# A change to a kernel

A Trainium2 kernel in Tile for eight cores. Each change is traced through the code before it is run; then its result is given, and at the end why.

## The inputs

The reference program's inputs, by name, type and shape, before any split over the cores:

~~~text
x: bfloat16 [8, 512, 32, 32]
L0_conv_norm_w: bfloat16 [512]
L0_conv_norm_b: bfloat16 [512]
L0_conv_qkv_w: bfloat16 [1536, 512]
L0_conv_qkv_b: bfloat16 [1536]
L0_conv_proj_w: bfloat16 [512, 512]
L0_conv_proj_b: bfloat16 [512]
L1_conv_gn_gamma: bfloat16 [512]
L1_conv_gn_beta: bfloat16 [512]
L1_conv_wq: bfloat16 [512, 512]
L1_conv_bq: bfloat16 [512]
L1_conv_wk: bfloat16 [512, 512]
L1_conv_bk: bfloat16 [512]
L1_conv_wv: bfloat16 [512, 512]
L1_conv_bv: bfloat16 [512]
L1_conv_wo: bfloat16 [512, 512]
L1_conv_bo: bfloat16 [512]
~~~

## The kernel

This version passes the check below.

~~~python
import math
from concourse import mybir
from concourse.libnrt import PhysicalAddress, get_dma_mask_from_physical, logical_to_physical_core_id
AF = mybir.ActivationFunctionType
ALU = mybir.AluOpType
BF = mybir.dt.bfloat16
F32 = mybir.dt.float32
AX = mybir.AxisListType
C = 512
N = 1024
CT = 4
NH = 8
HD = 64
MT = N // 128
def input_shard_spec():
    return {"x": (("core_a", "core_b", "hbm"), None, None, None)}
def _select(nc, t, ncol, base, step, mult, op, fill):
    nc.gpsimd.affine_select(
        out=t, in_=t, compare_op=op, fill=fill, base=base, pattern=[[step, ncol]], channel_multiplier=mult
    )
def kernel(tc, ins, outs):
    nc = tc.nc
    out = outs[0]
    x_d = ins["x"][0].rearrange("(t p) h w -> p t (h w)", p=128)
    outv = out.rearrange("b (t p) h w -> b p t (h w)", p=128)
    mm = nc.tensor.matmul
    V, A, G, S = nc.vector, nc.scalar, nc.gpsimd, nc.sync
    keep = tc.sbuf_pool(name="keep", bufs=1)
    psum = tc.psum_pool(name="psum", bufs=1)
    with keep as kp, psum as pp:
        def ring(dt=F32, shape=(128, 2, 512)):
            return pp.tile(list(shape), dt, name="r", tag="r", bufs=3)
        def small():
            return pp.tile([128, 16], F32, name="oS", tag=("oA", "oB")[next(tog) % 2], bufs=1)
        tog = iter(range(100000))
        x = kp.tile([128, CT, N], BF, name="x")
        y = kp.tile([128, CT, N], BF, name="y")
        kk = kp.tile([128, CT, N], BF, name="kk")
        vv = kp.tile([128, MT, C], BF, name="vv")
        yz = kp.tile([128, CT, N], BF, name="yz")
        AT = kp.tile([128, CT, C], BF, name="AT")
        WovT = kp.tile([128, CT, C], BF, name="WovT")
        wpT = kp.tile([128, CT, C], BF, name="wpT")
        vnames = [
            ("L0_conv_norm_w", 4), ("L0_conv_norm_b", 4), ("L0_conv_qkv_b", 12), ("L0_conv_proj_b", 4),
            ("L1_conv_gn_gamma", 4), ("L1_conv_gn_beta", 4), ("L1_conv_bq", 4), ("L1_conv_bv", 4), ("L1_conv_bo", 4),
        ]
        nv = sum(n for _, n in vnames)
        vraw = kp.tile([nv, 128], BF, name="vraw")
        vec = kp.tile([128, nv], BF, name="vec")
        vecf = kp.tile([128, nv], F32, name="vecf")
        ident = kp.tile([128, 128], BF, name="ident")
        grp = kp.tile([128, 128], F32, name="grp")
        ones = kp.tile([128, 128], BF, name="ones")
        onesf = kp.tile([128, 128], F32, name="onesf")
        def sm(name, shape, dt=F32):
            return kp.tile([128] + list(shape), dt, name=name)
        offs = {}
        o = 0
        for nm, n in vnames:
            offs[nm] = o
            o += n
        def col(nm, t, n=1, f=True):
            return (vecf if f else vec)[:, offs[nm] + t:offs[nm] + t + n]
        with tc.sbuf_pool(name="l0", bufs=1) as lp, tc.manual_schedule(engines={mybir.EngineType.PE}):
            h = lp.tile([128, CT, N], BF, name="h")
            q = lp.tile([128, CT, N], BF, name="q")
            k = lp.tile([128, CT, N], BF, name="k")
            va = lp.tile([128, MT, NH, HD + 1], BF, name="va")
            wT = lp.tile([128, CT, 3 * C], BF, name="wT")
            wk = lp.tile([128, CT, C], BF, name="wk")
            wq = lp.tile([128, CT, C], BF, name="wq")
            wv = lp.tile([128, CT, C], BF, name="wv")
            woT = lp.tile([128, CT, C], BF, name="woT")
            wqT = lp.tile([128, CT, C], BF, name="wqT")
            wvT = lp.tile([128, CT, C], BF, name="wvT")
            wk_d = ins["L1_conv_wk"].rearrange("(t p) c -> p t c", p=128)
            wq_d = ins["L1_conv_wq"].rearrange("(t p) c -> p t c", p=128)
            S.dma_start(out=wk[:, 0:2, :], in_=wk_d[:, 0:2, :])
            S.dma_start(out=wq[:, 0:2, :], in_=wq_d[:, 0:2, :])
            A.dma_start(out=wk[:, 2:4, :], in_=wk_d[:, 2:4, :])
            A.dma_start(out=wq[:, 2:4, :], in_=wq_d[:, 2:4, :])
            for t in range(CT):
                S.dma_start(out=x[:, t, :], in_=x_d[:, t, :])
            for nm, n in vnames:
                G.dma_start(out=vraw[offs[nm]:offs[nm] + n, :], in_=ins[nm].rearrange("(t p) -> t p", p=128))
            wqkv = ins["L0_conv_qkv_w"]
            for part in range(3):
                for t in range(CT):
                    S.dma_start_transpose(
                        out=wT[:, t, part * C:(part + 1) * C],
                        in_=wqkv[part * C:(part + 1) * C, t * 128:(t + 1) * 128],
                    )
            S.dma_start(out=wv[:], in_=ins["L1_conv_wv"].rearrange("(t p) c -> p t c", p=128))
            for nm, dst in (("L1_conv_wo", woT), ("L0_conv_proj_w", wpT), ("L1_conv_wq", wqT), ("L1_conv_wv", wvT)):
                for t in range(CT):
                    S.dma_start_transpose(out=dst[:, t, :], in_=ins[nm][:, t * 128:(t + 1) * 128])
            G.memset(ident[:], 1.0)
            _select(nc, ident[:], 128, 0, -1, 1, ALU.is_equal, 0.0)
            G.memset(grp[:], 1.0 / 16.0)
            for g in range(8):
                sl = grp[:, g * 16:(g + 1) * 16]
                _select(nc, sl, 16, -16 * g, 0, 1, ALU.is_ge, 0.0)
                _select(nc, sl, 16, 16 * g + 15, 0, -1, ALU.is_ge, 0.0)
            G.memset(ones[:], 1.0)
            G.memset(onesf[:], 1.0)
            G.memset(va[:, :, :, HD:HD + 1], 1.0)
            mhalf = kp.tile([128, 8], F32, name="mhalf")
            G.memset(mhalf[:], -0.5)
            psa = [ring(), ring()]
            for ot in range(CT):
                for ct in range(CT):
                    mm(psa[ct // 2][:, ct % 2, :], lhsT=wk[:, ot, ct * 128:(ct + 1) * 128], rhs=wq[:, ot, :], start=ot == 0, stop=ot == CT - 1)
            pt = pp.tile([128, nv], BF, name="pt", tag="oA", bufs=1)
            nc.tensor.transpose(pt[:], vraw[:], ident[0:nv, 0:nv])
            V.tensor_copy(vec[:], pt[:])
            V.tensor_copy(vecf[:], pt[:])
            for ct in range(CT):
                A.activation(AT[:, ct, :], psa[ct // 2][:, ct % 2, :], AF.Copy, scale=col("L1_conv_gn_gamma", ct))
            st3 = sm("st3", [CT, 3])
            for t in range(CT):
                bs = lp.tile([128, 2, 6], F32, name="bs", bufs=4)
                for j in range(2):
                    V.bn_stats(bs[:, j, :], x[:, t, j * 512:(j + 1) * 512])
                V.bn_aggr(st3[:, t, 0:2], bs[:].rearrange("p a b -> p (a b)"))
                V.tensor_tensor(st3[:, t, 2:3], st3[:, t, 0:1], st3[:, t, 0:1], ALU.mult)
            pg = small()
            mm(pg[:, 0:12], lhsT=grp[:], rhs=st3[:].rearrange("p a b -> p (a b)"), start=True, stop=True)
            gm = sm("gm", [CT, 3])
            V.tensor_copy(gm[:].rearrange("p a b -> p (a b)"), pg[:, 0:12])
            var = sm("var", [CT])
            V.tensor_tensor(var[:], gm[:, :, 0], gm[:, :, 0], ALU.mult)
            V.tensor_tensor(var[:], gm[:, :, 2], var[:], ALU.subtract)
            V.tensor_tensor(var[:], gm[:, :, 1], var[:], ALU.add)
            V.tensor_scalar(var[:], var[:], 0.0, 1e-5, ALU.max, ALU.add)
            rs = sm("rs", [CT])
            G.tensor_tensor(rs[:], var[:], mhalf[:, 0:CT], ALU.pow)
            sc = sm("sc", [CT])
            sh = sm("sh", [CT])
            V.tensor_tensor(sc[:], rs[:], col("L0_conv_norm_w", 0, 4), ALU.mult)
            V.tensor_tensor(sh[:], gm[:, :, 0], sc[:], ALU.mult)
            V.tensor_tensor(sh[:], col("L0_conv_norm_b", 0, 4), sh[:], ALU.subtract)
            for t in range(CT):
                V.tensor_scalar(h[:, t, :], x[:, t, :], sc[:, t:t + 1], sh[:, t:t + 1], ALU.mult, ALU.add)
            def proj_qk(items):
                ps = ring()
                for i, (is_k, t, ch) in enumerate(items):
                    base = C if is_k else 0
                    for c in range(CT):
                        mm(ps[:, i, :], lhsT=wT[:, c, base + t * 128:base + (t + 1) * 128], rhs=h[:, c, ch * 512:(ch + 1) * 512], start=c == 0, stop=c == CT - 1)
                    if is_k:
                        V.tensor_copy(k[:, t, ch * 512:(ch + 1) * 512], ps[:, i, :])
                    else:
                        V.tensor_scalar(q[:, t, ch * 512:(ch + 1) * 512], ps[:, i, :], col("L0_conv_qkv_b", t), None, ALU.add)
            def proj_v(ms):
                ps = ring()
                for i, m in enumerate(ms):
                    for c in range(CT):
                        mm(ps[:, i, :], lhsT=h[:, c, m * 128:(m + 1) * 128], rhs=wT[:, c, 2 * C:3 * C], start=c == 0, stop=c == CT - 1)
                    V.tensor_copy(va[:, m, :, 0:HD], ps[:, i, :].rearrange("p (a b) -> p a b", b=HD))
            def wov(cts):
                ps = ring()
                for i, ct in enumerate(cts):
                    for ot in range(CT):
                        mm(ps[:, i, :], lhsT=wv[:, ot, ct * 128:(ct + 1) * 128], rhs=woT[:, ot, :], start=ot == 0, stop=ot == CT - 1)
                    V.tensor_scalar(WovT[:, ct, :], ps[:, i, :], col("L1_conv_gn_gamma", ct), None, ALU.mult)
            gb = sm("gb", [CT, 2], BF)
            eq = sm("eq", [CT, 2], BF)
            ev = sm("ev", [CT, 2], BF)
            wu = sm("wu", [CT, 2], BF)
            zz = sm("zz", [CT, 2])
            pbm = sm("pbm", [CT])
            m0 = sm("m0", [1])
            msum = sm("msum", [1])
            def vec_a():
                V.tensor_reduce(msum[:], gm[:, :, 0], AX.X, ALU.add)
                ps = ring()
                mm(ps[:, 0, 0:1], lhsT=onesf[:], rhs=msum[:], start=True, stop=True)
                V.tensor_scalar(m0[:], ps[:, 0, 0:1], 1.0 / C, None, ALU.mult)
                for ct in range(CT):
                    for c in range(CT):
                        mm(ps[:, 1, ct:ct + 1], lhsT=wpT[:, c, ct * 128:(ct + 1) * 128], rhs=col("L0_conv_qkv_b", 8 + c, 1, False), start=(ct == 0 and c == 0), stop=c == CT - 1, skip_group_check=True)
                V.tensor_tensor(pbm[:], ps[:, 1, 0:4], col("L0_conv_proj_b", 0, 4), ALU.add)
                V.tensor_scalar(pbm[:], pbm[:], m0[:], None, ALU.subtract)
            def vec_b():
                V.tensor_copy(gb[:, :, 0], col("L1_conv_gn_gamma", 0, 4, False))
                V.tensor_copy(gb[:, :, 1], col("L1_conv_gn_beta", 0, 4, False))
                ps = ring()
                for i, (dst, wt_, bn) in enumerate(((eq, wqT, "L1_conv_bq"), (ev, wvT, "L1_conv_bv"))):
                    for ot in range(CT):
                        for c in range(CT):
                            mm(ps[:, i, ot * 2:ot * 2 + 2], lhsT=wt_[:, c, ot * 128:(ot + 1) * 128], rhs=gb[:, c, :], start=(c == 0 and ot == 0), stop=c == CT - 1, skip_group_check=True)
                    V.tensor_copy(dst[:, :, 0], ps[:, i, 0:8:2])
                    V.tensor_tensor(dst[:, :, 1], ps[:, i, 1:8:2], col(bn, 0, 4), ALU.add)
            def vec_c():
                ps = ring()
                for i, (wt_, e) in enumerate(((wk, eq), (woT, ev))):
                    for ct in range(CT):
                        for ot in range(CT):
                            mm(ps[:, i, ct * 2:ct * 2 + 2], lhsT=wt_[:, ot, ct * 128:(ct + 1) * 128], rhs=e[:, ot, :], start=(ct == 0 and ot == 0), stop=ot == CT - 1, skip_group_check=True)
                V.tensor_tensor(wu[:], ps[:, 0, 0:8].rearrange("p (a b) -> p a b", b=2), col("L1_conv_gn_gamma", 0, 4).unsqueeze(2).to_broadcast([128, CT, 2]), ALU.mult)
                V.tensor_copy(zz[:].rearrange("p a b -> p (a b)"), ps[:, 1, 0:8])
            on = {}
            oT = {}
            acc = {}
            def qk2(half, p, g):
                pes = []
                ss = [ring(), ring()]
                for i in range(2):
                    m = 2 * g + i
                    for hh in range(2):
                        r = slice(hh * 64, hh * 64 + 64)
                        mm(ss[i][:, hh, :], lhsT=k[r, p, m * 128:(m + 1) * 128], rhs=q[r, p, half * 512:(half + 1) * 512], start=True, stop=True)
                for i in range(2):
                    pe = lp.tile([128, 2, 512], BF, name="pe", bufs=6)
                    A.activation(pe[:], ss[i][:], AF.Exp, scale=1.0 / math.sqrt(HD))
                    pes.append(pe)
                return pes
            def pv2(half, p, g, pes):
                if g == 0:
                    acc[0] = pp.tile([128, 4, HD + 1], F32, name="oA", tag="oA", bufs=1)
                    acc[1] = pp.tile([128, 4, HD + 1], F32, name="oB", tag="oB", bufs=1)
                for i in range(2):
                    m = 2 * g + i
                    for hh in range(2):
                        for nt in range(4):
                            mm(acc[hh][:, nt, :], lhsT=pes[i][:, hh, nt * 128:(nt + 1) * 128], rhs=va[:, m, 2 * p + hh, :],
                               start=(m == 0 and nt == 0), stop=m == MT - 1, skip_group_check=True)
                if g == 3:
                    for hh in range(2):
                        rc = lp.tile([128, 4], F32, name="rc", bufs=4)
                        V.reciprocal(rc[:], acc[hh][:, :, HD])
                        V.tensor_tensor(
                            on[half][:, :, (2 * p + hh) * HD:(2 * p + hh + 1) * HD], acc[hh][:, :, 0:HD],
                            rc[:].unsqueeze(2).to_broadcast([128, 4, HD]), ALU.mult)
            def otr(half, ps_):
                pt = ring(BF, (128, 2, 1024))
                for i, p in enumerate(ps_):
                    for nt in range(4):
                        nc.tensor.transpose(pt[:, i, nt * 128:(nt + 1) * 128], on[half][:, nt, p * 128:(p + 1) * 128], ident[:])
                    V.tensor_copy(oT[half][:, p, :], pt[:, i, 0:512])
            ysum = sm("ysum", [8])
            ysq = sm("ysq", [8])
            def proj_o(half, ts):
                ps = ring()
                for j, t in enumerate(ts):
                    for c in range(CT):
                        mm(ps[:, j, :], lhsT=wpT[:, c, t * 128:(t + 1) * 128], rhs=oT[half][:, c, :], start=c == 0, stop=c == CT - 1)
                    sl = slice(half * 512, (half + 1) * 512)
                    i = half * 4 + t
                    V.scalar_tensor_tensor(y[:, t, sl], ps[:, j, :], pbm[:, t:t + 1], x[:, t, sl], ALU.add, ALU.add, accum_out=ysum[:, i:i + 1])
                    jk = lp.tile([128, 512], BF, name="jk", bufs=2)
                    A.activation(jk[:], y[:, t, sl], AF.Square, accum_out=ysq[:, i:i + 1])
            def l1_k(half, ts):
                sl = slice(half * 512, (half + 1) * 512)
                ps = ring()
                for j, t in enumerate(ts):
                    for c in range(CT):
                        mm(ps[:, j, :], lhsT=AT[:, c, t * 128:(t + 1) * 128], rhs=y[:, c, sl], start=c == 0, stop=c == CT - 1)
                    V.tensor_scalar(kk[:, t, sl], ps[:, j, :], col("L1_conv_gn_gamma", t), None, ALU.mult)
            def l1_v(jts):
                ps = ring()
                for j, jt in enumerate(jts):
                    for c in range(CT):
                        mm(ps[:, j, :], lhsT=y[:, c, jt * 128:(jt + 1) * 128], rhs=WovT[:, c, :], start=c == 0, stop=c == CT - 1)
                A.copy(vv[:, jts[0]:jts[1] + 1, :], ps[:])
            proj_qk([(True, 0, 0), (False, 0, 0)])
            proj_qk([(True, 0, 1)])
            proj_v([0, 1])
            fill = {
                (0, 0, 0): [lambda: proj_v([2, 3])],
                (0, 0, 1): [lambda: proj_v([4, 5])],
                (0, 0, 2): [lambda: proj_v([6, 7]), lambda: proj_qk([(True, 1, 0), (False, 1, 0)])],
                (0, 0, 3): [lambda: proj_qk([(True, 1, 1)])],
                (0, 1, 0): [lambda: proj_qk([(True, 2, 0)])],
                (0, 1, 1): [lambda: proj_qk([(False, 2, 0), (True, 2, 1)])],
                (0, 1, 2): [lambda: proj_qk([(True, 3, 0)])],
                (0, 1, 3): [lambda: proj_qk([(False, 3, 0), (True, 3, 1)])],
                (0, 2, 0): [lambda: proj_qk([(False, 0, 1)])],
                (0, 2, 1): [lambda: proj_qk([(False, 1, 1)])],
                (0, 2, 2): [lambda: proj_qk([(False, 2, 1)])],
                (0, 2, 3): [lambda: proj_qk([(False, 3, 1)])],
                (0, 3, 0): [vec_a, lambda: wov([0])],
                (0, 3, 1): [vec_b, lambda: wov([1])],
                (0, 3, 2): [vec_c, lambda: wov([2])],
                (0, 3, 3): [lambda: wov([3])],
                (1, 0, 1): [lambda: otr(0, [0, 1]), lambda: otr(0, [2, 3])],
                (1, 0, 2): [lambda: proj_o(0, [0])],
                (1, 0, 3): [lambda: proj_o(0, [1])],
                (1, 1, 0): [lambda: proj_o(0, [2])],
                (1, 1, 1): [lambda: proj_o(0, [3])],
                (1, 1, 3): [lambda: l1_k(0, [0])],
                (1, 2, 0): [lambda: l1_k(0, [1])],
                (1, 2, 1): [lambda: l1_k(0, [2])],
                (1, 2, 2): [lambda: l1_k(0, [3])],
                (1, 3, 1): [lambda: otr(1, [0, 1])],
            }
            seq = [(hf, p, g) for hf in range(2) for p in range(4) for g in range(4)]
            prev = None
            for hf in range(2):
                on[hf] = lp.tile([128, 4, C], BF, name="on", bufs=2)
                oT[hf] = lp.tile([128, CT, 512], BF, name="oT", bufs=2)
            for st in seq:
                pes = qk2(*st)
                if prev is not None:
                    pv2(*prev[0], prev[1])
                for f in fill.get(st, []):
                    f()
                prev = (st, pes)
            pv2(*prev[0], prev[1])
            l1_v([0, 1])
            otr(1, [2, 3])
            l1_v([2, 3])
            proj_o(1, [0, 1])
            proj_o(1, [2, 3])
            l1_k(1, [0, 1])
            l1_k(1, [2, 3])
            s2 = sm("s2", [2])
            V.tensor_reduce(s2[:, 0:1], ysum[:], AX.X, ALU.add)
            V.tensor_reduce(s2[:, 1:2], ysq[:], AX.X, ALU.add)
            ps = small()
            mm(ps[:, 0:2], lhsT=onesf[:], rhs=s2[:], start=True, stop=True)
            tot = sm("tot", [2])
            V.tensor_scalar(tot[:], ps[:, 0:2], 1.0 / (C * N), None, ALU.mult)
            l1_v([4, 5])
            l1_v([6, 7])
            v1 = sm("v1", [1])
            V.tensor_tensor(v1[:], tot[:, 0:1], tot[:, 0:1], ALU.mult)
            V.tensor_tensor(v1[:], tot[:, 1:2], v1[:], ALU.subtract)
            V.tensor_scalar(v1[:], v1[:], 0.0, 1e-5, ALU.max, ALU.add)
            rstd = sm("rstd", [1])
            G.tensor_tensor(rstd[:], v1[:], mhalf[:, 0:1], ALU.pow)
            rsc = sm("rsc", [1])
            V.tensor_scalar(rsc[:], rstd[:], 1.0 / math.sqrt(C), None, ALU.mult)
            esc = sm("esc", [1])
            V.tensor_tensor(esc[:], rstd[:], rsc[:], ALU.mult)
            nmr = sm("nmr", [1])
            V.tensor_scalar(nmr[:], tot[:, 0:1], rstd[:], -1.0, ALU.mult, ALU.mult)
            ps = small()
            for jt in range(MT):
                for c in range(CT):
                    mm(ps[:, jt * 2:jt * 2 + 2], lhsT=y[:, c, jt * 128:(jt + 1) * 128], rhs=wu[:, c, :], start=(jt == 0 and c == 0), stop=c == CT - 1, skip_group_check=True)
            kd = sm("kd", [16])
            V.tensor_copy(kd[:], ps[:])
            kb = sm("kb", [MT])
            V.scalar_tensor_tensor(kb[:], kd[:, 0:16:2], nmr[:], kd[:, 1:16:2], ALU.mult, ALU.add)
            V.tensor_scalar(kb[:], kb[:], rsc[:], None, ALU.mult)
            zc = sm("zc", [CT])
            V.scalar_tensor_tensor(zc[:], zz[:, :, 0], nmr[:], zz[:, :, 1], ALU.mult, ALU.add)
            V.scalar_tensor_tensor(zc[:], zc[:], m0[:], col("L1_conv_bo", 0, 4), ALU.add, ALU.add)
            for t in range(CT):
                V.tensor_scalar(yz[:, t, :], y[:, t, :], zc[:, t:t + 1], None, ALU.add)
        WS = [384, 384, 256]
        GR = [2, 2, 1]
        P, SP = mybir.EngineType.Pool, mybir.EngineType.SP
        with tc.sbuf_pool(name="l1", bufs=1, reuse_waits="tile") as lp, tc.manual_schedule(engines={mybir.EngineType.PE}):
            pieces = []
            i0 = 0
            for ch, W in enumerate(WS):
                for t0 in range(0, CT, GR[ch]):
                    pieces.append((ch, i0, W, t0, GR[ch]))
                i0 += W
            res = [lp.tile([128, g, W], BF, name=f"res{i}") for i, (ch, i0, W, t0, g) in enumerate(pieces)]
            every = [lp.tile([128, 8, g * W], BF, name=f"every{i}") for i, (ch, i0, W, t0, g) in enumerate(pieces)]
            rank0 = [list(range(8))]
            p1 = {}
            pa = {}
            R = {}
            def qk(ch):
                W = WS[ch]
                isl = slice(sum(WS[:ch]), sum(WS[:ch]) + W)
                p1[ch] = lp.tile([128, MT, W], BF, name="p1", bufs=2)
                pa[ch] = lp.tile([128, W], F32, name="pa", bufs=2)
                for g in range(4):
                    s = ring()
                    for i in range(2):
                        jt = 2 * g + i
                        for c in range(CT):
                            mm(s[:, i, 0:W], lhsT=kk[:, c, jt * 128:(jt + 1) * 128], rhs=y[:, c, isl], start=c == 0, stop=c == CT - 1)
                    for i in range(2):
                        jt = 2 * g + i
                        A.activation(p1[ch][:, jt, :], s[:, i, 0:W], AF.Exp, scale=esc[:], bias=kb[:, jt:jt + 1])
                        if jt == 1:
                            V.tensor_tensor(pa[ch][:], p1[ch][:, 0, :], p1[ch][:, 1, :], ALU.add)
                        elif jt > 1:
                            V.tensor_tensor(pa[ch][:], pa[ch][:], p1[ch][:, jt, :], ALU.add)
            def denom(ch):
                W = WS[ch]
                accb = lp.tile([128, W], BF, name="accb", bufs=2)
                V.tensor_copy(accb[:], pa[ch][:])
                R[ch] = lp.tile([128, W], F32, name="R", bufs=2)
                ps = pp.tile([128, 16], F32, name="oS", tag="oA", bufs=1)
                for it in range(W // 128):
                    mm(ps[:, it:it + 1], lhsT=accb[:, it * 128:(it + 1) * 128], rhs=ones[:, 0:1], start=it == 0, stop=True, skip_group_check=True)
                rc = lp.tile([128, 4], F32, name="rc1", bufs=2)
                V.reciprocal(rc[:, 0:W // 128], ps[:, 0:W // 128])
                V.tensor_scalar(rc[:, 0:W // 128], rc[:, 0:W // 128], rstd[:], None, ALU.mult)
                dg = lp.tile([128, 4, 128], BF, name="dg", bufs=2)
                for it in range(W // 128):
                    V.tensor_scalar(dg[:, it, :], ident[:], rc[:, it:it + 1], None, ALU.mult)
                return dg
            def bcast(ch, dg):
                W = WS[ch]
                psr = pp.tile([128, 512], F32, name="oR", tag="oB", bufs=1)
                mm(psr[:, 0:W], lhsT=ones[:], rhs=dg[:].rearrange("p a b -> p (a b)")[:, 0:W], start=True, stop=True)
                A.copy(R[ch][:], psr[:, 0:W])
            def pv(ch, ts):
                W = WS[ch]
                i0 = sum(WS[:ch])
                ps = ring()
                for i, t in enumerate(ts):
                    for jt in range(MT):
                        mm(ps[:, i, 0:W], lhsT=vv[:, jt, t * 128:(t + 1) * 128], rhs=p1[ch][:, jt, :], start=jt == 0, stop=jt == MT - 1)
                return ps
            def fin(ch, ps, ts):
                W = WS[ch]
                i0 = sum(WS[:ch])
                for i, t in enumerate(ts):
                    tm = lp.tile([128, W], BF, name="tm", bufs=4)
                    V.tensor_tensor(tm[:], ps[:, i, 0:W], R[ch][:], ALU.mult)
                    j = next(n for n, pc in enumerate(pieces) if pc[0] == ch and pc[3] <= t < pc[3] + pc[4])
                    V.tensor_tensor(res[j][:, t - pieces[j][3], :], tm[:], yz[:, t, i0:i0 + W], ALU.add)
            with tc.collective(replica_groups=rank0, shared_outs=[e[:] for e in every], sems=len(pieces)) as cc:
                def send(j):
                    ch, i0, W, t0, g = pieces[j]
                    for arm in tc.SwitchCoreId([P, SP], n=128):
                        rank = arm.logical % 8
                        if rank:
                            dst = PhysicalAddress.from_phys(logical_to_physical_core_id(arm.logical - rank, arm.node_id_4, trn_type="TRN2"))
                            mask = get_dma_mask_from_physical(arm.pa.phys, dst.phys)
                            engs = [e for e in range(16) if mask >> e & 1][-8:]
                            cc.remote_dma(every[j][:, rank, :], res[j][:].rearrange("p a b -> p (a b)"), remote_sem=cc.sems[j], pid=dst.pnc, routing_id=dst.rid, dma_engine_mask=sum(1 << e for e in engs))
                        else:
                            if j == 0:
                                cc.wait_entry_barrier(synchronizes=[e[:] for e in every])
                            cc.wait_inc(cc.sems[j], 56, acquire=[every[j][:]])
                            for b in range(8):
                                src = res[j][:] if b == 0 else every[j][:, b].rearrange("p (t w) -> p t w", t=g)
                                S.dma_start(out=outv[b][:, t0:t0 + g, i0:i0 + W], in_=src)
                qk(0)
                for ch in range(len(WS)):
                    if ch + 1 < len(WS):
                        qk(ch + 1)
                    dg = denom(ch)
                    ps = pv(ch, [0, 1])
                    bcast(ch, dg)
                    fin(ch, ps, [0, 1])
                    ps = pv(ch, [2, 3])
                    fin(ch, ps, [2, 3])
                    for j, pc in enumerate(pieces):
                        if pc[0] == ch:
                            send(j)
~~~

## The check

Each version is built for the chip and then run in the instruction-level simulator with its race detector on. The run must end, and the outputs must be finite and agree with the reference within bounds. A version can fail by a data race, a semaphore race, a deadlock, NaN or inf, wrong values, a read of memory that it has not written, or a refusal by the build. The simulator fills memory that was never written with NaN and refuses most reads of bytes that still belong to an earlier tile. Tile gives a tile its slot at its first write; tiles of one tag take their slots in the order in which the code first writes them, while other ready work may be reordered; a deadlock over slots is found when the kernel is built.

## Change 1, to the kernel above

~~~diff
--- before.py
+++ after.py
@@ -76,16 +76,16 @@
             wvT = lp.tile([128, CT, C], BF, name="wvT")
             wk_d = ins["L1_conv_wk"].rearrange("(t p) c -> p t c", p=128)
             wq_d = ins["L1_conv_wq"].rearrange("(t p) c -> p t c", p=128)
-            S.dma_start(out=wk[:, 0:2, :], in_=wk_d[:, 0:2, :])
-            S.dma_start(out=wq[:, 0:2, :], in_=wq_d[:, 0:2, :])
-            A.dma_start(out=wk[:, 2:4, :], in_=wk_d[:, 2:4, :])
-            A.dma_start(out=wq[:, 2:4, :], in_=wq_d[:, 2:4, :])
             for t in range(CT):
-                S.dma_start(out=x[:, t, :], in_=x_d[:, t, :])
+                (S, A)[t % 2].dma_start(out=x[:, t, :], in_=x_d[:, t, :])
             for nm, n in vnames:
                 G.dma_start(out=vraw[offs[nm]:offs[nm] + n, :], in_=ins[nm].rearrange("(t p) -> t p", p=128))
+            S.dma_start(out=wk[:, 0:2, :], in_=wk_d[:, 0:2, :])
+            A.dma_start(out=wq[:, 0:2, :], in_=wq_d[:, 0:2, :])
+            S.dma_start(out=wk[:, 2:4, :], in_=wk_d[:, 2:4, :])
+            A.dma_start(out=wq[:, 2:4, :], in_=wq_d[:, 2:4, :])
             wqkv = ins["L0_conv_qkv_w"]
-            for part in range(3):
+            for part in (1, 0, 2):
                 for t in range(CT):
                     S.dma_start_transpose(
                         out=wT[:, t, part * C:(part + 1) * C],
@@ -117,20 +117,25 @@
             V.tensor_copy(vecf[:], pt[:])
             for ct in range(CT):
                 A.activation(AT[:, ct, :], psa[ct // 2][:, ct % 2, :], AF.Copy, scale=col("L1_conv_gn_gamma", ct))
-            st3 = sm("st3", [CT, 3])
-            for t in range(CT):
+            st2 = sm("st2", [CT, 2])
+            for t in (0, 2, 3):
                 bs = lp.tile([128, 2, 6], F32, name="bs", bufs=4)
                 for j in range(2):
                     V.bn_stats(bs[:, j, :], x[:, t, j * 512:(j + 1) * 512])
-                V.bn_aggr(st3[:, t, 0:2], bs[:].rearrange("p a b -> p (a b)"))
-                V.tensor_tensor(st3[:, t, 2:3], st3[:, t, 0:1], st3[:, t, 0:1], ALU.mult)
+                ag = lp.tile([128, 2], F32, name="ag", bufs=4)
+                V.bn_aggr(ag[:], bs[:].rearrange("p a b -> p (a b)"))
+                V.tensor_copy(st2[:, t, 0:1], ag[:, 0:1])
+                V.scalar_tensor_tensor(st2[:, t, 1:2], ag[:, 0:1], ag[:, 0:1], ag[:, 1:2], ALU.mult, ALU.add)
+            jx = lp.tile([128, N], BF, name="jx", bufs=2)
+            A.activation(jx[:], x[:, 1, :], AF.Copy, scale=1.0 / N, accum_out=st2[:, 1, 0:1])
+            jx = lp.tile([128, N], BF, name="jx", bufs=2)
+            A.activation(jx[:], x[:, 1, :], AF.Square, scale=1.0 / math.sqrt(N), accum_out=st2[:, 1, 1:2])
             pg = small()
-            mm(pg[:, 0:12], lhsT=grp[:], rhs=st3[:].rearrange("p a b -> p (a b)"), start=True, stop=True)
-            gm = sm("gm", [CT, 3])
-            V.tensor_copy(gm[:].rearrange("p a b -> p (a b)"), pg[:, 0:12])
+            mm(pg[:, 0:8], lhsT=grp[:], rhs=st2[:].rearrange("p a b -> p (a b)"), start=True, stop=True)
+            gm = sm("gm", [CT, 2])
+            V.tensor_copy(gm[:].rearrange("p a b -> p (a b)"), pg[:, 0:8])
             var = sm("var", [CT])
-            V.tensor_tensor(var[:], gm[:, :, 0], gm[:, :, 0], ALU.mult)
-            V.tensor_tensor(var[:], gm[:, :, 2], var[:], ALU.subtract)
+            V.scalar_tensor_tensor(var[:], gm[:, :, 0], -1.0, gm[:, :, 0], ALU.mult, ALU.mult)
             V.tensor_tensor(var[:], gm[:, :, 1], var[:], ALU.add)
             V.tensor_scalar(var[:], var[:], 0.0, 1e-5, ALU.max, ALU.add)
             rs = sm("rs", [CT])
@@ -142,28 +147,32 @@
             V.tensor_tensor(sh[:], col("L0_conv_norm_b", 0, 4), sh[:], ALU.subtract)
             for t in range(CT):
                 V.tensor_scalar(h[:, t, :], x[:, t, :], sc[:, t:t + 1], sh[:, t:t + 1], ALU.mult, ALU.add)
-            def proj_qk(items):
+            def u_qk(is_k, t, ch):
+                def f(ps):
+                    base = C if is_k else 0
+                    for c in range(CT):
+                        mm(ps, lhsT=wT[:, c, base + t * 128:base + (t + 1) * 128], rhs=h[:, c, ch * 512:(ch + 1) * 512], start=c == 0, stop=c == CT - 1)
+                    if is_k:
+                        V.tensor_copy(k[:, t, ch * 512:(ch + 1) * 512], ps)
+                    else:
+                        V.tensor_scalar(q[:, t, ch * 512:(ch + 1) * 512], ps, col("L0_conv_qkv_b", t), None, ALU.add)
+                return f
+            def u_v(m):
+                def f(ps):
+                    for c in range(CT):
+                        mm(ps, lhsT=h[:, c, m * 128:(m + 1) * 128], rhs=wT[:, c, 2 * C:3 * C], start=c == 0, stop=c == CT - 1)
+                    V.tensor_copy(va[:, m, :, 0:HD], ps.rearrange("p (a b) -> p a b", b=HD))
+                return f
+            def u_wov(ct):
+                def f(ps):
+                    for ot in range(CT):
+                        mm(ps, lhsT=wv[:, ot, ct * 128:(ct + 1) * 128], rhs=woT[:, ot, :], start=ot == 0, stop=ot == CT - 1)
+                    V.tensor_scalar(WovT[:, ct, :], ps, col("L1_conv_gn_gamma", ct), None, ALU.mult)
+                return f
+            def run(*units):
                 ps = ring()
-                for i, (is_k, t, ch) in enumerate(items):
-                    base = C if is_k else 0
-                    for c in range(CT):
-                        mm(ps[:, i, :], lhsT=wT[:, c, base + t * 128:base + (t + 1) * 128], rhs=h[:, c, ch * 512:(ch + 1) * 512], start=c == 0, stop=c == CT - 1)
-                    if is_k:
-                        V.tensor_copy(k[:, t, ch * 512:(ch + 1) * 512], ps[:, i, :])
-                    else:
-                        V.tensor_scalar(q[:, t, ch * 512:(ch + 1) * 512], ps[:, i, :], col("L0_conv_qkv_b", t), None, ALU.add)
-            def proj_v(ms):
-                ps = ring()
-                for i, m in enumerate(ms):
-                    for c in range(CT):
-                        mm(ps[:, i, :], lhsT=h[:, c, m * 128:(m + 1) * 128], rhs=wT[:, c, 2 * C:3 * C], start=c == 0, stop=c == CT - 1)
-                    V.tensor_copy(va[:, m, :, 0:HD], ps[:, i, :].rearrange("p (a b) -> p a b", b=HD))
-            def wov(cts):
-                ps = ring()
-                for i, ct in enumerate(cts):
-                    for ot in range(CT):
-                        mm(ps[:, i, :], lhsT=wv[:, ot, ct * 128:(ct + 1) * 128], rhs=woT[:, ot, :], start=ot == 0, stop=ot == CT - 1)
-                    V.tensor_scalar(WovT[:, ct, :], ps[:, i, :], col("L1_conv_gn_gamma", ct), None, ALU.mult)
+                for i, u in enumerate(units):
+                    u(ps[:, i, :])
             gb = sm("gb", [CT, 2], BF)
             eq = sm("eq", [CT, 2], BF)
             ev = sm("ev", [CT, 2], BF)
@@ -241,59 +250,67 @@
                     V.tensor_copy(oT[half][:, p, :], pt[:, i, 0:512])
             ysum = sm("ysum", [8])
             ysq = sm("ysq", [8])
-            def proj_o(half, ts):
-                ps = ring()
-                for j, t in enumerate(ts):
-                    for c in range(CT):
-                        mm(ps[:, j, :], lhsT=wpT[:, c, t * 128:(t + 1) * 128], rhs=oT[half][:, c, :], start=c == 0, stop=c == CT - 1)
+            def u_po(half, t):
+                def f(ps):
+                    for c in range(CT):
+                        mm(ps, lhsT=wpT[:, c, t * 128:(t + 1) * 128], rhs=oT[half][:, c, :], start=c == 0, stop=c == CT - 1)
                     sl = slice(half * 512, (half + 1) * 512)
                     i = half * 4 + t
-                    V.scalar_tensor_tensor(y[:, t, sl], ps[:, j, :], pbm[:, t:t + 1], x[:, t, sl], ALU.add, ALU.add, accum_out=ysum[:, i:i + 1])
+                    V.scalar_tensor_tensor(y[:, t, sl], ps, pbm[:, t:t + 1], x[:, t, sl], ALU.add, ALU.add, accum_out=ysum[:, i:i + 1])
                     jk = lp.tile([128, 512], BF, name="jk", bufs=2)
                     A.activation(jk[:], y[:, t, sl], AF.Square, accum_out=ysq[:, i:i + 1])
-            def l1_k(half, ts):
-                sl = slice(half * 512, (half + 1) * 512)
-                ps = ring()
-                for j, t in enumerate(ts):
-                    for c in range(CT):
-                        mm(ps[:, j, :], lhsT=AT[:, c, t * 128:(t + 1) * 128], rhs=y[:, c, sl], start=c == 0, stop=c == CT - 1)
-                    V.tensor_scalar(kk[:, t, sl], ps[:, j, :], col("L1_conv_gn_gamma", t), None, ALU.mult)
-            def l1_v(jts):
-                ps = ring()
-                for j, jt in enumerate(jts):
-                    for c in range(CT):
-                        mm(ps[:, j, :], lhsT=y[:, c, jt * 128:(jt + 1) * 128], rhs=WovT[:, c, :], start=c == 0, stop=c == CT - 1)
-                A.copy(vv[:, jts[0]:jts[1] + 1, :], ps[:])
-            proj_qk([(True, 0, 0), (False, 0, 0)])
-            proj_qk([(True, 0, 1)])
-            proj_v([0, 1])
+                return f
+            def u_lk(half, t, act=False):
+                def f(ps):
+                    sl = slice(half * 512, (half + 1) * 512)
+                    for c in range(CT):
+                        mm(ps, lhsT=AT[:, c, t * 128:(t + 1) * 128], rhs=y[:, c, sl], start=c == 0, stop=c == CT - 1)
+                    if act:
+                        A.activation(kk[:, t, sl], ps, AF.Copy, scale=col("L1_conv_gn_gamma", t))
+                    else:
+                        V.tensor_scalar(kk[:, t, sl], ps, col("L1_conv_gn_gamma", t), None, ALU.mult)
+                return f
+            def u_lv(jt):
+                def f(ps):
+                    for c in range(CT):
+                        mm(ps, lhsT=y[:, c, jt * 128:(jt + 1) * 128], rhs=WovT[:, c, :], start=c == 0, stop=c == CT - 1)
+                    A.copy(vv[:, jt, :], ps)
+                return f
+            def U(*units):
+                return lambda: run(*units)
+            run(u_qk(True, 0, 0), u_qk(False, 0, 0))
             fill = {
-                (0, 0, 0): [lambda: proj_v([2, 3])],
-                (0, 0, 1): [lambda: proj_v([4, 5])],
-                (0, 0, 2): [lambda: proj_v([6, 7]), lambda: proj_qk([(True, 1, 0), (False, 1, 0)])],
-                (0, 0, 3): [lambda: proj_qk([(True, 1, 1)])],
-                (0, 1, 0): [lambda: proj_qk([(True, 2, 0)])],
-                (0, 1, 1): [lambda: proj_qk([(False, 2, 0), (True, 2, 1)])],
-                (0, 1, 2): [lambda: proj_qk([(True, 3, 0)])],
-                (0, 1, 3): [lambda: proj_qk([(False, 3, 0), (True, 3, 1)])],
-                (0, 2, 0): [lambda: proj_qk([(False, 0, 1)])],
-                (0, 2, 1): [lambda: proj_qk([(False, 1, 1)])],
-                (0, 2, 2): [lambda: proj_qk([(False, 2, 1)])],
-                (0, 2, 3): [lambda: proj_qk([(False, 3, 1)])],
-                (0, 3, 0): [vec_a, lambda: wov([0])],
-                (0, 3, 1): [vec_b, lambda: wov([1])],
-                (0, 3, 2): [vec_c, lambda: wov([2])],
-                (0, 3, 3): [lambda: wov([3])],
-                (1, 0, 1): [lambda: otr(0, [0, 1]), lambda: otr(0, [2, 3])],
-                (1, 0, 2): [lambda: proj_o(0, [0])],
-                (1, 0, 3): [lambda: proj_o(0, [1])],
-                (1, 1, 0): [lambda: proj_o(0, [2])],
-                (1, 1, 1): [lambda: proj_o(0, [3])],
-                (1, 1, 3): [lambda: l1_k(0, [0])],
-                (1, 2, 0): [lambda: l1_k(0, [1])],
-                (1, 2, 1): [lambda: l1_k(0, [2])],
-                (1, 2, 2): [lambda: l1_k(0, [3])],
+                (0, 0, 0): [U(u_v(0), u_v(1))],
+                (0, 0, 1): [U(u_qk(True, 0, 1)), U(u_v(2), u_v(3))],
+                (0, 0, 2): [U(u_v(4), u_v(5))],
+                (0, 0, 3): [U(u_qk(True, 1, 0), u_qk(False, 1, 0)), U(u_v(6), u_v(7))],
+                (0, 1, 0): [U(u_qk(True, 1, 1))],
+                (0, 1, 1): [U(u_qk(True, 2, 0))],
+                (0, 1, 2): [U(u_qk(False, 2, 0))],
+                (0, 1, 3): [U(u_qk(True, 2, 1))],
+                (0, 2, 0): [U(u_qk(True, 3, 0))],
+                (0, 2, 1): [U(u_qk(False, 3, 0))],
+                (0, 2, 2): [U(u_qk(True, 3, 1))],
+                (0, 2, 3): [U(u_qk(False, 0, 1))],
+                (0, 3, 0): [U(u_wov(0))],
+                (0, 3, 1): [vec_a],
+                (0, 3, 2): [U(u_wov(1))],
+                (0, 3, 3): [U(u_qk(False, 1, 1))],
+                (1, 0, 0): [U(u_wov(2))],
+                (1, 0, 1): [lambda: otr(0, [0, 1])],
+                (1, 0, 2): [lambda: otr(0, [2, 3])],
+                (1, 0, 3): [U(u_po(0, 0))],
+                (1, 1, 0): [U(u_qk(False, 2, 1))],
+                (1, 1, 1): [U(u_po(0, 1))],
+                (1, 1, 2): [U(u_po(0, 2))],
+                (1, 1, 3): [U(u_qk(False, 3, 1))],
+                (1, 2, 0): [U(u_po(0, 3))],
+                (1, 2, 1): [U(u_wov(3))],
+                (1, 2, 2): [vec_b],
+                (1, 2, 3): [U(u_lk(0, 0))],
+                (1, 3, 0): [vec_c],
                 (1, 3, 1): [lambda: otr(1, [0, 1])],
+                (1, 3, 2): [U(u_lk(0, 1))],
             }
             seq = [(hf, p, g) for hf in range(2) for p in range(4) for g in range(4)]
             prev = None
@@ -307,14 +324,15 @@
                 for f in fill.get(st, []):
                     f()
                 prev = (st, pes)
+            run(u_lk(0, 2), u_lk(0, 3))
             pv2(*prev[0], prev[1])
-            l1_v([0, 1])
+            run(u_lv(0), u_lv(1))
             otr(1, [2, 3])
-            l1_v([2, 3])
-            proj_o(1, [0, 1])
-            proj_o(1, [2, 3])
-            l1_k(1, [0, 1])
-            l1_k(1, [2, 3])
+            run(u_lv(2), u_lv(3))
+            run(u_po(1, 0), u_po(1, 1))
+            run(u_po(1, 2), u_po(1, 3))
+            run(u_lk(1, 0), u_lk(1, 1, True))
+            run(u_lk(1, 2), u_lk(1, 3, True))
             s2 = sm("s2", [2])
             V.tensor_reduce(s2[:, 0:1], ysum[:], AX.X, ALU.add)
             V.tensor_reduce(s2[:, 1:2], ysq[:], AX.X, ALU.add)
@@ -322,8 +340,8 @@
             mm(ps[:, 0:2], lhsT=onesf[:], rhs=s2[:], start=True, stop=True)
             tot = sm("tot", [2])
             V.tensor_scalar(tot[:], ps[:, 0:2], 1.0 / (C * N), None, ALU.mult)
-            l1_v([4, 5])
-            l1_v([6, 7])
+            run(u_lv(4), u_lv(5))
+            run(u_lv(6), u_lv(7))
             v1 = sm("v1", [1])
             V.tensor_tensor(v1[:], tot[:, 0:1], tot[:, 0:1], ALU.mult)
             V.tensor_tensor(v1[:], tot[:, 1:2], v1[:], ALU.subtract)
@@ -350,8 +368,8 @@
             V.scalar_tensor_tensor(zc[:], zc[:], m0[:], col("L1_conv_bo", 0, 4), ALU.add, ALU.add)
             for t in range(CT):
                 V.tensor_scalar(yz[:, t, :], y[:, t, :], zc[:, t:t + 1], None, ALU.add)
-        WS = [384, 384, 256]
-        GR = [2, 2, 1]
+        WS = [256, 256, 256, 256]
+        GR = [2, 2, 2, 2]
         P, SP = mybir.EngineType.Pool, mybir.EngineType.SP
         with tc.sbuf_pool(name="l1", bufs=1, reuse_waits="tile") as lp, tc.manual_schedule(engines={mybir.EngineType.PE}):
             pieces = []
@@ -437,16 +455,21 @@
                             for b in range(8):
                                 src = res[j][:] if b == 0 else every[j][:, b].rearrange("p (t w) -> p t w", t=g)
                                 S.dma_start(out=outv[b][:, t0:t0 + g, i0:i0 + W], in_=src)
+                def emit(ch):
+                    dg = denom(ch)
+                    for ts in ([0, 1], [2, 3]):
+                        ps = pv(ch, ts)
+                        if ts[0] == 0:
+                            bcast(ch, dg)
+                        fin(ch, ps, ts)
+                        for j, pc in enumerate(pieces):
+                            if pc[0] == ch and pc[3] in ts:
+                                send(j)
                 qk(0)
-                for ch in range(len(WS)):
-                    if ch + 1 < len(WS):
-                        qk(ch + 1)
-                    dg = denom(ch)
-                    ps = pv(ch, [0, 1])
-                    bcast(ch, dg)
-                    fin(ch, ps, [0, 1])
-                    ps = pv(ch, [2, 3])
-                    fin(ch, ps, [2, 3])
-                    for j, pc in enumerate(pieces):
-                        if pc[0] == ch:
-                            send(j)
+                qk(1)
+                emit(0)
+                qk(2)
+                emit(1)
+                qk(3)
+                emit(2)
+                emit(3)
~~~

### Trace

1. Hunks in order.
 - Loads: `x` slices alternate between the SP and ACT queues, the `wk`/`wq` halves follow, and the transposes go in part order 1, 0, 2.
 - Statistics: `st3`/`gm` of [CT,3] become `st2`/`gm` of [CT,2]. New tiles are `ag` and `jx`. Slice t=1 moves to ScalarE.
 - The projections become unit closures, called by `run`, which takes one ring tile per call.
 - `fill` is rewritten over the 32 steps.
 - Tail: `u_lk(0,2)` and `u_lk(0,3)` come before the last `pv2`; two `kk` evacuations go to ScalarE; `l1_v` copies one bank at a time.
 - Layer 1: `WS` is four 256s, `GR` is four 2s, and `emit` sends after each half.

2. Loads. Does any reader lose its writer? `x` t=0,2 goes on S and t=1,3 on A, so all four are written. `wk[:, 0:2]` and `wk[:, 2:4]` are both present, and so are the two halves of `wq`. `for part in (1, 0, 2)` covers each 512-column third of `wT`. Two transposing streams in flight would corrupt each other, as the Trainium skill's DMA page warns. Every transpose is still `S.dma_start_transpose`; ACT carries only plain copies. One transposing stream remains.

3. Statistics, t=0. `bn_aggr(ag)` gives mean and variance. Then `scalar_tensor_tensor(st2[:, t, 1:2], ag0, ag0, ag1, mult, add)` gives mean·mean+var = E[x²]. The scalar is an fp32 [128,1] operand, which is legal. For t=1, Copy with scale 1/1024 and `accum_out` sums x/1024, the mean; Square with scale 1/32 sums x²/1024 = E[x²]. Both columns therefore mean the same thing in all four slices. The loop (0,2,3) plus slice 1 fills all eight floats before `mm(pg[:, 0:8], ...)`, whose contiguous rhs is 8 wide.

4. Is the variance sign right? `(gm0 * -1.0) * gm0` is -mean², then `gm[:, :, 1] + var` gives E[x²]-mean². That matches the old expression, and the clamp at 0 stays. Later users, `sh` and `vec_a`, read only `gm[:, :, 0]`, which still exists. Does the bf16 `jx` lose precision in the sum? The activation-tables page says the accumulator adds the fp32 results, and `st2` is fp32. Two `jx` tiles with bufs=2 need no wait on each other, and nothing reads them.

5. ScalarE and VectorE both write `st2`, at different bytes: ACT writes slice 1, DVE slices 0, 2 and 3. The matmul reads all of it, so Tile waits for both engines. Could this form a cycle? PE order is the `psa` matmuls, the `pt` transpose, then `pg`. `pg` takes oA after the two copies of `pt`; ACT's `jx` work needs only `x`. The AT activations need `psa` and `vecf`, both earlier on PE. No edge points backwards.

6. `fill` against `qk2`, for half 0. `run(u_qk(True,0,0), u_qk(False,0,0))` precedes step (0,0,0), which reads k columns 0–255.
 - Step (0,0,2) reads m=4,5, columns 512–767; `u_qk(True, 0, 1)` is in (0,0,1).
 - p=1: k and q of chunk 0 come in (0,0,3), used in (0,1,0); k chunk 1 in (0,1,0), used in (0,1,2).
 - p=2: k in (0,1,1), q in (0,1,2), k chunk 1 in (0,1,3), used from (0,2,0) and at (0,2,2).
 - p=3: (0,2,0), (0,2,1) and (0,2,2), used from (0,3,0) and at (0,3,2).
 Each lands before its first reader.

7. Half 1: q of p=0 is made at (0,2,3), p=1 at (0,3,3), p=2 at (1,1,0), p=3 at (1,1,3). The readers are (1,0,0), (1,1,0), (1,2,0) and (1,3,0). The tightest is p=3, one step early, which suffices because the fill follows that step's own `qk2`.

8. `va` for `pv2`. `pv2(0,0,0)` runs inside step (0,0,1) before its fill; `u_v(0), u_v(1)` were in (0,0,0). `pv2(0,0,1)` runs in (0,0,2) and needs m=2,3 from (0,0,1). g=2 needs m=4,5 from (0,0,2); g=3 runs in (0,1,0) and needs 6,7 from (0,0,3). The late move of `u_v(0), u_v(1)` is thus covered.

9. Output projection. `on[0]` is complete after `pv2(0,3,3)`, run in (1,0,0). `otr` runs at (1,0,1) and (1,0,2), and the first `u_po(0,0)` is at (1,0,3). `pbm` comes from `vec_a` at (0,3,1). `u_lk(0,0)` reads all four channel slices of y, half 0; the last, `u_po(0,3)`, is at (1,2,0) and the reader at (1,2,3). `otr(1,[0,1])` at (1,3,1) follows `pv2(1,1,3)`, run in (1,2,0).

10. Is `kk` or `vv` left partly unwritten? `u_lk(0,·)` is at (1,2,3), (1,3,2) and the pair after the loop; `u_lk(1,·)` runs all four. `u_lv` 0..7 appear in pairs; 0–3 read y half 0, and 4–7 come after `u_po(1,·)`. `u_wov` 0,1,2,3 sit at (0,3,0), (0,3,2), (1,0,0) and (1,2,1), before any `u_lv`. `vec_b` at (1,2,2) feeds `vec_c` at (1,3,0). Everything is produced.

11. PSUM ring: three 4 KiB slots, six banks, plus oA and oB, eight in all, unchanged. Take step (0,0,1): `qk2` holds two slots, released by Exp; `run(u_qk(True,0,1))` takes the third, released by a copy; the next `run` takes the first Exp-freed slot. Exp needs a `pe` slot: at most four of six are live before `pv2` frees two. At the tail, `run(u_lk(0,2), u_lk(0,3))` before `pv2` waits only on Exp. No circular hold is visible.

12. Operand forms. `u(ps[:, i, :])` hands over a one-bank fp32 view; `ps.rearrange("p (a b) -> p a b", b=HD)` works on 512 columns. `A.activation(kk..., ps, AF.Copy, scale=col(...))` takes a PSUM input and an fp32 [128,1] scale. Closures take `t`, `ch` and `jt` as arguments, so late binding cannot alter them; `lp` in `u_po` is still the l0 pool when called.

13. Layer 1 pieces: four chunks × t0 in {0,2} gives 8 pieces, and the old list was 2+2+4 = 8, so `sems=len(pieces)` keeps eight. Piece j=2ch+t0/2 has g=2, W=256: `every[j]` rows are 512 elements, `res[j]` 2×256. `i0` is 0, 256, 512, 768. `fin` finds j for t=3 with t0=2, index 1. In `emit`, `pc[3] in ts` picks t0=0 then t0=2, so `send` runs 0..7, once each, after both columns of its `res` are written.

14. Semaphores: each piece has its own `cc.sems[j]`, seven senders over eight engines, and `wait_inc(..., 56)`. The entry barrier still goes with j==0, the first send. Can rank 0's SP wait stall peers? Peers depend on rank 0 only through that barrier, which precedes its first wait. The builder's inner handling of the barrier is not printed, but its call and order are unaltered.

15. Slots: `p1` bufs=2; `qk(2)` reuses chunk 0's slot after `emit(0)`, `qk(3)` chunk 1's after `emit(1)`. `emit(2)` follows `qk(3)` and reads the other slot. `dg` writes its first 2 of 4 blocks, and `bcast` reads 0:256, exactly those. `rc1` reads 0:2. Space: layer 1 shrinks in `p1`; layer 0 grows by about 4 KiB, far from full.

16. Weighing: nothing found fails on any schedule. The riskiest new access is ScalarE's `accum_out=st2[:, 1, ...]` beside DVE's writes, closed by the `pg` matmul reading the whole of `st2`, and by the matching E[x²] definition. The forecast is a pass, with small doubt left for the collective's unseen internals.

Verdict before the run: it passes the check (chance of passing: 85 in 100).

### Result

The version passed the check.

## Why change 1 passed

A near version read memory that it had not written, or went out of bounds:

~~~text
concourse.bass_interp.WorkerFailure: Worker process crashed during simulation: 1 (exit code 1), 2 (exit code 1), 3 (exit code 1), 4 (exit code 1), 5 (exit code 1), 6 (exit code 1), 7 (exit code 1), 8 (exit code 1)
Worker 1 raised RuntimeError: Attempt to read data for sbuf tensor va_123 (id: 24) accessed memory that's partially uninitialized
(The other workers' errors are in this exception's `raised`, and on stderr.)
~~~

From that version to this one:

~~~diff
--- before.py
+++ after.py
@@ -282,8 +282,8 @@
             fill = {
                 (0, 0, 0): [U(u_v(0), u_v(1))],
-                (0, 0, 1): [U(u_qk(True, 0, 1), u_v(2))],
-                (0, 0, 2): [U(u_v(3), u_v(4))],
-                (0, 0, 3): [U(u_v(5), u_v(6)), U(u_qk(True, 1, 0), u_qk(False, 1, 0))],
-                (0, 1, 0): [U(u_v(7), u_qk(True, 1, 1))],
+                (0, 0, 1): [U(u_qk(True, 0, 1)), U(u_v(2), u_v(3))],
+                (0, 0, 2): [U(u_v(4), u_v(5))],
+                (0, 0, 3): [U(u_qk(True, 1, 0), u_qk(False, 1, 0)), U(u_v(6), u_v(7))],
+                (0, 1, 0): [U(u_qk(True, 1, 1))],
                 (0, 1, 1): [U(u_qk(True, 2, 0))],
                 (0, 1, 2): [U(u_qk(False, 2, 0))],
~~~

The easiest place to break was `va`. `pv2` for a step runs one step later, before that step's `fill` entries: the loop calls `qk2(*st)`, then `pv2(*prev[0], prev[1])`, then `f()`. So `pv2(0,0,g)` needs rows m=2g and 2g+1 from fills of an earlier step.

Here `u_v(2), u_v(3)` sit in (0,0,1) and `pv2(0,0,1)` runs in (0,0,2). `u_v(4), u_v(5)` sit in (0,0,2), read in (0,0,3). `u_v(6), u_v(7)` sit in (0,0,3), read in (0,1,0).

The near version put `u_v(3), u_v(4)` in (0,0,2), so the matmuls of `pv2(0,0,1)` that read `va[:, 3, ...]` were issued ahead of its write. `u_v(5)` and `u_v(7)` were late in the same way for `pv2(0,0,2)` and `pv2(0,0,3)`. With PE under `tc.manual_schedule`, the code's order is kept, and no writer existed yet to wait for. The message names `va_123` as "partially uninitialized"; it names no row, so row 3 as the first is likely. "Partially" fits, since `G.memset(va[:, :, :, HD:HD + 1], 1.0)` fills only the ones column.

The deciding rule, a tile's rows written before the code reads them, comes from the code order and the checker's message.

On a chip. No chip run of this version is shown, and a pass in the simulator leaves that open.

The trace in hindsight. The forecast was right. Step 8 decided it: it ran `pv2` one step late, ahead of the fill, and matched all four pairs of `va` rows, three of which the near version breaks.

Step 7 is false in "The tightest is p=3, one step early". That q is written at (1,1,3) and first read at (1,3,0), five steps later; the tightest is p=2, from (1,1,0) to (1,2,0), four steps.

Step 11 is false in "waits only on Exp" for `run(u_lk(0,2), u_lk(0,3))`. The ring tile written three before it is that of `u_lk(0, 1)` in (1,3,2), which its `V.tensor_scalar` releases, not an Exp. The conclusion of no circular hold stands.

Step 14 left the barrier's inner handling open and step 15 formed no full space total ("far from full"); the pass settles both for the build and simulator only.

To carry over. When fill work is regrouped in a software-pipelined loop, list for each delayed consumer the step it really runs in, and whether it comes before that step's fills, then check every row index it reads against an earlier step's producer.
